# A change to a kernel

A Trainium2 kernel in raw Bass. Each change is traced through the code before it is run; then its result is given, and at the end why.

## The inputs

From the reference program:

~~~python
kernel_name = 'mk_metaformer_d1_conv_nhwc512_r4_12a823'
~~~

The reference program's inputs, by name, type and shape:

~~~text
x: float32 [2, 16, 64, 128]
L0_conv_ln_s_g: float32 [4, 128]
L0_conv_ln_s_b: float32 [4, 128]
L0_conv_w_qkv_s: float32 [4, 128, 384]
L0_conv_w_out_s: float32 [4, 128, 128]
L0_conv_b_out_s: float32 [4, 128]
L0_conv_ln_t_g: float32 [4, 128]
L0_conv_ln_t_b: float32 [4, 128]
L0_conv_w_qkv_t: float32 [4, 128, 384]
L0_conv_w_out_t: float32 [4, 128, 128]
L0_conv_b_out_t: float32 [4, 128]
L0_conv_ln_f_g: float32 [4, 128]
L0_conv_ln_f_b: float32 [4, 128]
L0_ffn_Wr: float32 [128, 8]
L0_ffn_W1: float32 [8, 128, 512]
L0_ffn_W2: float32 [8, 512, 128]
~~~

## The kernel

This version passes the check below. Parts that the changes do not touch are left out, as marked.

~~~python
from contextlib import ExitStack
import concourse.bass as bass
from concourse import mybir
ALU = mybir.AluOpType
# ... lines 5 to 10 stand in the diff
TOKENS = BATCH * TIME * PATCH
CHUNKS = TOKENS // P
HC = CHUNKS // BATCH
HT = TOKENS // BATCH
DEPTH, HEADS, DH = 4, 8, 16
PAIRS = HEADS // 2
# ... lines 17 to 22 stand in the diff
SWAP = [i ^ 1 for i in range(32)]
WQ, WK, WV, WO, GAMMA, BETA, WCOLS = 0, 128, 256, 384, 512, 513, 514
class Branch:
    def __init__(self, name, block, groups):
        self.name = name
        self.block = block
        self.blocks = P // block
        self.parts = P // block
# ... lines 31 to 34 left out
S, T, C, F, E = "s", "t", "c", "f", "e"
def layer_steps(n):
    p = n - 1
    lead = [("head", p, T, 1, 0)] if n else []
    before = [("mix", p, T, 1, 0), ("divide", p, T, 1, 0)] if n else []
    after = [("divide", p, T, 1, 1), ("out", p, T, 1, 0), ("stats", p, F, 1, 0)] if n else []
# ... lines 41 to 43 left out
    turn = [("turn", n + 1, S, 0, 0)] if n + 1 < DEPTH else []
    ahead = [("project", n + 1, S, 0, 0), ("values", n + 1, S, 0, 0)] if n + 1 < DEPTH else []
    return [
# ... lines 47 to 61 left out
        ("most", n, T, 1, 0), *turn, ("less", n, T, 1, 0), *ahead,
    ]
def all_steps():
    last = DEPTH - 1
    steps = [("stats", 0, C, 0, 0), ("stats", 0, C, 1, 0), ("normal", 0, C, 0, 0), ("stats", 0, S, 0, 0),
             ("normal", 0, C, 1, 0), ("normal", 0, S, 0, 0), ("turn", 0, S, 0, 0), ("project", 0, S, 0, 0),
             ("values", 0, S, 0, 0)]
    for n in range(DEPTH):
# ... lines 70 to 80 stand in the diff
        self.nth = nth
        self.proj, self.scores, self.turns, self.smalls = used
def numbered():
    used, seen, out = [0, 0, 0, 0], {}, {}
    for key in all_steps():
        step, kind = key[0], key[2]
        out[key] = Step(key, seen.get(step, 0), used)
        seen[step] = seen.get(step, 0) + 1
        takes = (0, 0, 2, 2 if kind == S else 4) if step == "mix" else USES.get(step, (0, 0, 0, 0))
        used = [a + b for a, b in zip(used, takes)]
    return out
STEPS = numbered()
PLAN = list(STEPS.values())
BRANCH = {S: SPATIAL, T: TEMPORAL}
def metaformer(nc, x, w_s, w_t, vec_in, rope_s, rope_t, headmask, ident_in, pairmask,
# ... lines 96 to 152 stand in the diff
        loaded = sem("loaded")
        x_loaded = [sem(f"x_loaded{i}") for i in range(BATCH)]
        ready = sem("ready")
        stat_done = sem("stat_done")
        var_ready = sem("var_ready")
# ... lines 158 to 160 left out
        turn_free = [sem(f"turn_free{i}") for i in range(2)]
        small_full = sem("small_full")
        small_free = [sem(f"small_free{i}") for i in range(2)]
# ... lines 164 to 169 left out
        score_full = sem("score_full")
        top_ready = sem("top_ready")
        score_free = sem("score_free")
# ... lines 173 to 176 left out
        mid_ready = sem("mid_ready")
        fin_step = sem("fin_step")
        res_ready = sem("res_ready")
        add_ready = sem("add_ready")
        wt_loaded = sem("wt_loaded")
# ... lines 182 to 222 stand in the diff
                sp.dma_start(half_of(x_in, half), half_of(x, half)).then_inc(x_loaded[half], 16)
            for dst, src in ((ws[:, :], w_s[0]), (ident[:, :], ident_in), (cs_s[:, :, :], rope_s),
# ... lines 225 to 230 stand in the diff
                sp.dma_start(vec[:, n % 2, :, :], vec_in[n:n + 1].broadcast_to([P, 4, P])).then_inc(vec_loaded[n % 2], 16)
                if n:
                    sp.wait_ge(small_full, STEPS["out", n - 1, T, 1, 0].smalls + 2)
                sp.dma_start(wt[:, :], w_t[n]).then_inc(wt_loaded, 16)
# ... lines 235 to 252 stand in the diff
            nc.gpsimd.memset(v_s[:, :, :, :], 0.0).then_inc(ready, 1)
            nc.gpsimd.memset(v_t[:, :, :, :], 0.0).then_inc(ready, 1)
            pool.wait_ge(ready, 1)
            for q in PLAN:
                if q.step == "stats":
                    pool.wait_ge(var_ready, q.nth + 1)
                    nc.gpsimd.tensor_tensor(rstd[:, q.nth % 4, :], veps[:, q.nth % 4, :], mhalf[:, :],
                                            ALU.pow).then_inc(rstd_ready, 1)
                elif q.step == "project":
                    for t in range(2):
                        tile = q.proj // 2 + t
                        cols = slice(q.half * HT + t * BANK, q.half * HT + (t + 1) * BANK)
                        pool.wait_ge(rope_done, 2 * tile + 1)
                        nc.gpsimd.tensor_tensor(qT[:, cols], rope1[:, (2 * tile) % 4, :], rope2[:, (2 * tile) % 4, :],
                                                ALU.add).then_inc(rope_sum, 1)
                        pool.wait_ge(rope_done, 2 * tile + 2)
                        if tile >= 2:
                            pool.wait_ge(key_ready, tile - 1)
                        nc.gpsimd.tensor_tensor(kR[:, tile % 2, :], rope1[:, (2 * tile + 1) % 4, :],
                                                rope2[:, (2 * tile + 1) % 4, :], ALU.add).then_inc(rope_sum, 1)
                elif q.step == "bias":
                    n = q.layer
                    if q.kind == S:
                        pool.wait_ge(vec_loaded[n % 2], 16 * (n // 2 + 1))
                        if q.half == 0:
                            nc.gpsimd.tensor_tensor(b_both[:, :], vec[:, n % 2, 0, :], vec[:, n % 2, 1, :],
                                                    ALU.add).then_inc(both_ready, 1)
                        pool.wait_ge(res_ready, 2 * n + q.half + 1)
                    else:
                        pool.wait_ge(mid_ready, 2 * (2 * n + q.half + 1))
                    row = 0 if q.kind == S else 3
# ... lines 284 to 289 stand in the diff
            act.wait_ge(ready, 9)
            for q in PLAN:
                if q.step == "turn":
                    if q.kind == T:
                        act.wait_ge(wt_loaded, 16 * (q.layer + 1))
                    elif q.kind == S and q.layer:
                        act.wait_ge(ws_loaded, 16 * q.layer)
                    for t in range(2):
                        u = q.turns + t
                        act.wait_ge(turn_full, u + 1)
# ... lines 300 to 305 stand in the diff
                        if q.kind == T:
                            src = src.rearrange("d (t p) -> d p t", p=PATCH)
                            dst = xnT[:, q.half * HT:(q.half + 1) * HT].rearrange("d (p t) -> d p t", t=TIME)[
                                :, :, t * 8:(t + 1) * 8]
                        nc.scalar.activation(dst, src, ACT.Identity, bias=w[:, BETA:BETA + 1],
                                             scale=w[:, GAMMA:GAMMA + 1]).then_inc(turn_free[u % 2], 1)
                elif q.step == "values":
                    br = BRANCH[q.kind]
                    v = v_s if q.kind == S else v_t
# ... lines 315 to 321 stand in the diff
                            last = nc.scalar.activation(v[rows, b0:b0 + 8, :, i * VW:i * VW + DH], src, ACT.Copy)
                        last.then_inc(small_free[u % 2], 1)
                elif q.step == "project":
                    for t in range(2):
                        tile = q.proj // 2 + t
                        cols = slice(q.half * HT + t * BANK, q.half * HT + (t + 1) * BANK)
                        act.wait_ge(rope_sum, 2 * tile + 2)
                        for e in range(2):
                            last = nc.scalar.activation(kE[:, e, cols], kR[:, tile % 2, :], ACT.Copy, scale=hmask[:, e:e + 1])
                        last.then_inc(key_ready, 1)
                elif q.step == "less":
                    i = STEPS["score", q.layer, q.kind, q.half, q.group].scores
                    for h in range(2):
                        act.wait_ge(score_free, 2 * i + h + 1)
                        p = prob[:, i % 2, :, 2 * h:2 * h + 2, :].rearrange("p g k n -> p g (k n)")
                        nc.scalar.activation(p, p, ACT.Exp, scale=SCALE).then_inc(prob_ready, 1)
                elif q.step in ("head", "mix"):
                    for k in range(2):
                        u = q.turns + k
                        act.wait_ge(turn_full, u + 1)
                        nc.scalar.activation(flat(probT[:, q.nth % 2, k + 2 * (q.step == "mix"), :, :]), turn[:, u % 2, :],
                                             ACT.Copy).then_inc(turn_free[u % 2], 1)
                elif q.step == "out":
                    for t in range(2):
                        u = q.turns + t
                        act.wait_ge(turn_full, u + 1)
                        src = turn[:, u % 2, :]
                        dst = oT[:, q.half * HT + t * BANK:q.half * HT + (t + 1) * BANK]
                        if q.kind == T:
                            src = src.rearrange("d (p t) -> d t p", t=TIME)
# ... lines 352 to 367 stand in the diff
            def turned(srcs, u):
                if u >= 2:
                    wait_read(pe, turn_free, u - 2)
                for j, src in enumerate(srcs):
                    last = nc.tensor.transpose(turn[:, u % 2, j * P:(j + 1) * P], src, ident[:, :])
                last.then_inc(turn_full, 1)
            def small_bank(u):
                if u >= 2:
                    wait_read(pe, small_free, u - 2)
                return small[:, u % 2, :]
            for q in PLAN:
# ... lines 379 to 381 left out
                if q.step == "turn":
                    normal = STEPS["normal", q.layer, q.kind, q.half, 0]
                    for t in range(2):
                        pe.wait_ge(nrm_ready, 2 * normal.nth + t + 1)
                        c0 = q.half * HC + 4 * t
                        turned([x_nrm[:, c, :] for c in range(c0, c0 + 4)], q.turns + t)
                elif q.step == "values":
                    for t in range(2):
                        bank = small_bank(q.smalls + t)
# ... lines 391 to 415 left out
                elif q.step == "score":
# ... lines 417 to 426 left out
                    for c in range(br.group_chunks):
                        chunk = q.half * HC + q.group * br.group_chunks + c
                        for b in range(br.blocks):
                            tok = chunk * P + b * n
                            for g in range(PAIRS):
                                rows = slice(32 * g, 32 * g + 32)
                                last = nc.tensor.matmul(
# ... lines 434 to 436 left out
                    last.then_inc(score_full, 1)
                elif q.step == "head":
                    i = STEPS["score", q.layer, q.kind, q.half, q.group].scores
                    pe.wait_ge(prob_ready, 2 * i + 1)
                    for k in range(2):
                        turned([prob[:, i % 2, g, k, :] for g in range(PAIRS)], q.turns + k)
                elif q.step == "mix":
                    i = STEPS["score", q.layer, q.kind, q.half, q.group].scores
                    head = STEPS["head", q.layer, q.kind, q.half, q.group]
                    values = STEPS["values", q.layer, q.kind, q.half, 0]
                    v = v_s if q.kind == S else v_t
                    def weighted(k):
# ... lines 449 to 458 stand in the diff
                            wait_read(pe, small_free, values.smalls + 1)
                        cols = bank[:, 0:16 * VW].rearrange("p (c g w) -> p c g w", c=2, g=PAIRS)
                        if q.kind == S:
                            cols = cols[:, k % 2:k % 2 + 1, :, :]
                        for b in range(br.blocks):
                            for g in range(PAIRS):
                                last = nc.tensor.matmul(
                                    cols[b * n:(b + 1) * n, :, g, :],
                                    probT[:, q.nth % 2, k, g, b * n:(b + 1) * n], v[:, blk0 + b, g, :], start=True, stop=True)
                        if full:
                            last.then_inc(small_full, 1)
# ... lines 470 to 473 left out
                    turned([prob[:, i % 2, g, 3, :] for g in range(PAIRS)], q.turns + 1)
                    weighted(2)
                    weighted(3)
                elif q.step == "out":
                    mix = STEPS["mix", q.layer, q.kind, q.half, br.groups - 1]
                    units = 2 if q.kind == S else 4
# ... lines 480 to 486 stand in the diff
                            wait_read(pe, turn_free, q.turns + 1)
                        wait_read(pe, turn_free, q.turns + t)
                        bank = small_bank(q.smalls + t)
                        for j in range(4):
                            c = q.half * HC + 4 * t + j
# ... lines 492 to 533 stand in the diff
            for br, v in ((SPATIAL, v_s), (TEMPORAL, v_t)):
                for i in range(br.parts):
                    nc.vector.memset(v[i * br.block:(i + 1) * br.block, :, :, i * VW + DH:(i + 1) * VW], 1.0).then_inc(ready, 1)
            dve.wait_ge(loaded, 16 * 7)
            moments = 0
            finals = 0
            for q in PLAN:
                if q.step == "stats":
                    if q.kind == C:
                        dve.wait_ge(x_loaded[q.half], 16)
                    if q.kind == E:
                        nc.vector.tensor_tensor(half_of(x_in, q.half), half_of(x_in, q.half), half_of(x_res, q.half),
                                                ALU.add).then_inc(add_ready, 1)
                        dve.wait_ge(add_ready, q.half + 1)
                    src = {C: x_in, S: x_res, T: x_mid, F: x_sum, E: x_in}[q.kind]
                    slot = q.nth % 4
                    for c in range(HC):
                        nc.vector.bn_stats(stats[:, c, :], src[:, q.half * HC + c, :]).then_inc(stat_done, 1)
# ... lines 552 to 559 left out
                elif q.step == "normal":
                    stat = STEPS["stats", q.layer, q.kind, q.half, 0]
                    slot = stat.nth % 4
                    src = {C: x_in, S: x_res, T: x_mid, F: x_sum, E: x_in}[q.kind]
                    dst = {C: x_res, F: x_nrm}.get(q.kind, x_nrm)
# ... lines 565 to 601 left out
                elif q.step == "most":
# ... lines 603 to 606 left out
                    nc.vector.tensor_reduce(top[:, i % 2, 0:rows],
                                            score[:, :, :].rearrange("p g (r n) -> p (g r) n", n=block_len),
                                            AX_X, ALU.max).then_inc(top_ready, 1)
                elif q.step == "less":
# ... lines 611 to 615 left out
                    for h in range(2):
                        tops = top[:, i % 2, 0:rows].rearrange("p (g r) -> p g r", g=PAIRS)[:, :, h * per // 2:(h + 1) * per // 2]
                        nc.vector.tensor_tensor(
# ... lines 619 to 621 left out
                            ALU.subtract).then_inc(score_free, 1)
                elif q.step == "divide":
                    mix = STEPS["mix", q.layer, q.kind, q.half, q.group if q.kind == S else 0]
                    first = mix.smalls + (0 if q.kind == S else 2 * q.group)
                    for z in range(2):
                        u = first + z
                        dve.wait_ge(small_full, u + 1)
# ... lines 629 to 635 stand in the diff
                    dve.wait_ge(bias_ready, STEPS["bias", q.layer, S, q.half, 0].nth + 1)
                    dve.wait_ge(both_ready, q.layer + 1)
                    for t in range(2):
                        u = q.smalls + t
                        c0 = q.half * HC + 4 * t
                        dve.wait_ge(small_full, u + 1)
                        src = small[:, u % 2, :].rearrange("p (c n) -> p c n", n=P)
                        nc.vector.tensor_tensor(x_mid[:, c0:c0 + 4, :], src, x_bias[:, c0:c0 + 4, :], ALU.add).then_inc(mid_ready, 1)
                        nc.vector.tensor_tensor(x_sum[:, c0:c0 + 4, :], src, b_both[:, None, :].broadcast_to([P, 4, P]),
                                                ALU.add).then_inc(small_free[u % 2], 1)
                    dve.wait_ge(mid_ready, 2 * (2 * q.layer + q.half + 1))
                elif q.step == "out":
                    for t in range(2):
                        u = q.smalls + t
                        c0 = q.half * HC + 4 * t
                        dve.wait_ge(small_full, u + 1)
                        z = flat(x_sum[:, c0:c0 + 4, :])
# ... lines 653 to 698 stand in the diff
    angle = (np.arange(length, dtype=np.float32)[:, None] * freq[None, :]).astype(np.float32)
    angle = np.repeat(angle, 2, axis=-1).T
    sign = np.where(np.arange(DH) % 2 == 0, -1.0, 1.0)[:, None]
    cos = np.tile(np.cos(angle.astype(np.float64)), (HEADS, 1))
    sin = np.tile(np.sin(angle.astype(np.float64)) * sign, (HEADS, 1))
# ... lines 704 to 744 left out
~~~

## The check

Each version is built for the chip and then run in the instruction-level simulator with its race detector on. The run must end, and the outputs must be finite and agree with the reference within bounds. A version can fail by a data race, a semaphore race, a deadlock, NaN or inf, wrong values, a read of memory that it has not written, or a refusal by the build. The simulator fills memory that was never written with NaN and refuses most reads of bytes that still belong to an earlier tile.

## Change 1, to the kernel above

~~~diff
--- before.py
+++ after.py
@@ -5,6 +5,7 @@
 ACT = mybir.ActivationFunctionType
 F32 = mybir.dt.float32
 BF16 = mybir.dt.bfloat16
+F32R = mybir.dt.float32r
 AX_X = mybir.AxisListType.X
 P = 128
 BATCH, TIME, PATCH = 2, 16, 64
@@ -17,6 +18,8 @@
 BANK = 512
 VW = DH + 1
 EXPERTS, FF = 8, 512
+ROUTE_OPS = 11
+ROUTE_LINKS = 2 * EXPERTS - 1 + 2 * ROUTE_OPS
 FC = FF // P
 CONV_EPS, NORM_EPS = 1e-6, 1e-5
 SCALE = DH ** -0.5
@@ -70,11 +73,12 @@
         steps += layer_steps(n)
     steps += [("stats", last, E, 0, 0), ("head", last, T, 1, 0), ("mix", last, T, 1, 0), ("divide", last, T, 1, 0),
               ("divide", last, T, 1, 1), ("normal", last, E, 0, 0), ("out", last, T, 1, 0),
-              ("stats", last, F, 1, 0), ("turn", last, E, 0, 0), ("normal", last, F, 1, 0), ("stats", last, E, 1, 0),
-              ("normal", last, E, 1, 0), ("turn", last, E, 1, 0)]
+              ("turn", last, E, 0, 0), ("stats", last, F, 1, 0), ("split", last, E, 0, 0), ("logits", last, E, 0, 0),
+              ("normal", last, F, 1, 0), ("stats", last, E, 1, 0), ("route", last, E, 0, 0),
+              ("normal", last, E, 1, 0), ("turn", last, E, 1, 0), ("split", last, E, 1, 0), ("logits", last, E, 1, 0)]
     return steps
 USES = {"project": (4, 0, 0, 0), "values": (0, 0, 0, 2), "score": (0, 1, 0, 0), "turn": (0, 0, 2, 0),
-        "head": (0, 0, 2, 0), "out": (0, 0, 2, 2)}
+        "head": (0, 0, 2, 0), "out": (0, 0, 2, 2), "logits": (0, 0, 0, 1)}
 class Step:
     def __init__(self, key, nth, used):
         self.step, self.layer, self.kind, self.half, self.group = key
@@ -96,57 +100,61 @@
                router, w1, w2, out):
     ctx = ExitStack()
     with ctx:
-        def sb(name, shape, dt=F32):
-            return ctx.enter_context(nc.sbuf_tensor(name, shape, dt))
+        def sb(name, shape, dt=F32, until=ctx):
+            return until.enter_context(nc.sbuf_tensor(name, shape, dt))
         def sem(name):
             return ctx.enter_context(nc.semaphore(name))
         x_in = sb("x_in", [P, CHUNKS, P])
-        x_res = sb("x_res", [P, CHUNKS, P])
-        x_bias = sb("x_bias", [P, CHUNKS, P])
-        x_mid = sb("x_mid", [P, CHUNKS, P])
-        x_sum = sb("x_sum", [P, CHUNKS, P])
-        x_nrm = sb("x_nrm", [P, CHUNKS, P])
         xnT = sb("xnT", [P, TOKENS])
         oT = xnT
-        qT = sb("qT", [P, TOKENS])
-        kE = sb("kE", [P, 2, TOKENS])
-        kR = sb("kR", [P, 2, BANK])
-        rope1 = sb("rope1", [P, 4, BANK])
-        rope2 = sb("rope2", [P, 4, BANK])
-        v_s = sb("v_s", [P, 32, PAIRS, 2 * VW])
-        v_t = sb("v_t", [P, 32, PAIRS, 4 * VW])
-        prob = sb("prob", [P, 2, PAIRS, 4, P])
-        probT = sb("probT", [P, 2, 4, PAIRS, P])
-        top = sb("top", [P, 2, 4 * BANK // 32])
-        den = sb("den", [P, 2, 16])
-        o_nrm = sb("o_nrm", [P, 8, 2 * P])
-        ws = sb("ws", [P, WCOLS])
-        wt = sb("wt", [P, WCOLS])
-        vec = sb("vec", [P, 2, 4, P])
-        b_both = sb("b_both", [P, P])
-        cs_s = sb("cs_s", [P, 2, PATCH])
-        cs_t = sb("cs_t", [P, 2, TIME])
-        hmask = sb("hmask", [P, 2])
+        x_hi = sb("x_hi", [P, TOKENS], F32R)
+        x_lo = sb("x_lo", [P, TOKENS], F32R)
+        w_raw = sb("w_raw", [P, 2, FF])
+        w_even = sb("w_even", [P, 2, 2, FF], F32R)
         ident = sb("ident", [P, P])
-        pmask = sb("pmask", [2, P + BANK], BF16)
-        stats = sb("stats", [P, HC, 6])
-        mv = sb("mv", [P, 4, HC, 2])
-        veps = sb("veps", [P, 4, HC])
-        rstd = sb("rstd", [P, 4, HC])
-        mhalf = sb("mhalf", [P, HC])
         rt = sb("rt", [P, EXPERTS])
-        w1_sb = qT[:, 0:2 * FF].rearrange("p (s n) -> p s n", s=2)
-        w2_sb = qT[:, 2 * FF:4 * FF].rearrange("p (s c n) -> p s c n", s=2, c=FC)
-        hid = kE[:, :, :].rearrange("p s (c n) -> p s c n", c=FC)
-        gate = sb("gate", [P, CHUNKS, 2, EXPERTS // 2])
+        gate = sb("gate", [P, EXPERTS, CHUNKS])
+        logit = sb("logit", [P, CHUNKS, EXPERTS])
         lg = sb("lg", [P, CHUNKS, EXPERTS])
         lmax = sb("lmax", [P, CHUNKS])
         lsum = sb("lsum", [P, CHUNKS])
         prb = sb("prb", [P, CHUNKS, EXPERTS])
-        above = rope1[:, 0:2, :].rearrange("p a b -> p (a b)").rearrange("p (c e f) -> p c e f", c=CHUNKS, e=EXPERTS)
-        ties = rope2[:, 0:2, :].rearrange("p a b -> p (a b)").rearrange("p (c e f) -> p c e f", c=CHUNKS, e=EXPERTS)
+        above = sb("above", [P, HC, EXPERTS, EXPERTS])
         before = sb("before", [P, EXPERTS, EXPERTS])
         rank = sb("rank", [P, CHUNKS, EXPERTS])
+        layers = ctx.enter_context(ExitStack())
+        def lb(name, shape, dt=F32):
+            return sb(name, shape, dt, layers)
+        x_res = lb("x_res", [P, CHUNKS, P])
+        x_bias = lb("x_bias", [P, CHUNKS, P])
+        x_mid = lb("x_mid", [P, CHUNKS, P])
+        x_sum = lb("x_sum", [P, CHUNKS, P])
+        x_nrm = lb("x_nrm", [P, CHUNKS, P])
+        qT = lb("qT", [P, TOKENS])
+        kE = lb("kE", [P, 2, TOKENS])
+        kR = lb("kR", [P, 2, BANK])
+        rope1 = lb("rope1", [P, 4, BANK])
+        rope2 = lb("rope2", [P, 4, BANK])
+        v_s = lb("v_s", [P, 16, PAIRS, 2 * VW])
+        v_t = lb("v_t", [P, 16, PAIRS, 4 * VW])
+        prob = lb("prob", [P, 2, PAIRS, 4, P])
+        probT = lb("probT", [P, 2, 4, PAIRS, P])
+        top = lb("top", [P, 2, 4 * BANK // 32])
+        den = lb("den", [P, 2, 16])
+        o_nrm = lb("o_nrm", [P, 4, 2 * P])
+        ws = lb("ws", [P, WCOLS])
+        wt = lb("wt", [P, WCOLS])
+        vec = lb("vec", [P, 2, 4, P])
+        b_both = lb("b_both", [P, P])
+        cs_s = lb("cs_s", [P, 2, PATCH])
+        cs_t = lb("cs_t", [P, 2, TIME])
+        hmask = lb("hmask", [P, 2])
+        pmask = lb("pmask", [2, P + BANK], BF16)
+        stats = lb("stats", [P, HC, 6])
+        mv = lb("mv", [P, 4, HC, 2])
+        veps = lb("veps", [P, 4, HC])
+        rstd = lb("rstd", [P, 4, HC])
+        mhalf = lb("mhalf", [P, HC])
         score = ctx.enter_context(nc.psum_tensor("score", [P, 4, BANK], F32))
         turn = ctx.enter_context(nc.psum_tensor("turn", [P, 2, BANK], F32))
         small = ctx.enter_context(nc.psum_tensor("small", [P, 2, BANK], F32))
@@ -182,41 +190,72 @@
         vec_loaded = [sem(f"vec_loaded{i}") for i in range(2)]
         ws_loaded = sem("ws_loaded")
         route = sem("route")
-        lg_ready = sem("lg_ready")
         lg_sub = sem("lg_sub")
         lg_exp = sem("lg_exp")
-        w_loaded = [sem(f"w_loaded{i}") for i in range(2)]
+        split_done = sem("split_done")
+        raw_loaded = sem("raw_loaded")
+        rounded = sem("rounded")
+        w_split = sem("w_split")
+        gates_turned = sem("gates_turned")
+        gates_out = sem("gates_out")
+        gates_kept = sem("gates_kept")
+        gate_loaded = [sem(f"gate_loaded{e}") for e in range(EXPERTS)]
         h_full = sem("h_full")
-        h_free = sem("h_free")
+        h_ready = sem("h_ready")
+        lo_ready = sem("lo_ready")
         y_full = sem("y_full")
-        y_free = sem("y_free")
+        y_gated = sem("y_gated")
+        y_added = sem("y_added")
+        sum_turned = sem("sum_turned")
+        out_ready = sem("out_ready")
         stored = sem("stored")
-        arrived = sem("arrived")
-        go = sem("go")
-        left = sem("left")
-        EXPERT_SEMS = [*w_loaded, h_full, h_free, y_full, y_free]
-        def turn_end(eng):
-            eng.drain().then_inc(arrived, 1)
-            eng.wait_ge(go, 1)
-            eng.drain().then_inc(left, 1)
-        def turn_clear(sp, sems, engines):
-            sp.wait_ge(arrived, engines)
-            sp.drain()
-            for s in (*sems, arrived):
-                sp.sem_clear(s)
-            sp.drain().then_inc(go, 1)
-            sp.wait_ge(left, engines)
-            sp.drain()
-            sp.sem_clear(go)
-            sp.sem_clear(left)
-            sp.drain()
         def wait_read(eng, frees, use):
             eng.wait_ge(frees[use % 2], use // 2 + 1)
         def half_of(t, half):
             return t[:, half * HC:(half + 1) * HC, :]
         def flat(ap):
             return ap.rearrange("p c n -> p (c n)")
-        block = ctx.enter_context(nc.Block())
+        def load_expert(sp, e):
+            if e:
+                sp.wait_ge(w_split, e)
+            sp.dma_start(w_raw[:, 0, :], w1[e]).then_inc(raw_loaded, 16)
+            sp.dma_start(w_raw[:, 1, :], w2[e].rearrange("p c n -> p (c n)")).then_inc(raw_loaded, 16)
+        def split_expert(pool, e, dst):
+            pool.wait_ge(raw_loaded, 32 * (e + 1))
+            nc.gpsimd.tensor_copy(dst[:, 0], w_raw[:, :, :]).then_inc(rounded, 1)
+            pool.wait_ge(rounded, e + 1)
+            nc.gpsimd.tensor_tensor(dst[:, 1], w_raw[:, :, :], dst[:, 0].bitcast(F32), ALU.subtract).then_inc(w_split, 1)
+        def exp_logits(act, half):
+            act.wait_ge(lg_sub, half + 1)
+            c = slice(half * HC, (half + 1) * HC)
+            nc.scalar.activation(prb[:, c, :], lg[:, c, :], ACT.Exp).then_inc(lg_exp, 1)
+        def route_half(dve, half, links):
+            def link(ins):
+                links[0] += 1
+                ins.then_inc(route, 1)
+                dve.wait_ge(route, links[0])
+            c = slice(half * HC, (half + 1) * HC)
+            shape = [P, HC, EXPERTS]
+            square = [P, HC, EXPERTS, EXPERTS]
+            link(nc.vector.tensor_reduce(lmax[:, c], logit[:, c, :], AX_X, ALU.max))
+            nc.vector.tensor_tensor(lg[:, c, :], logit[:, c, :], lmax[:, c, None].broadcast_to(shape),
+                                    ALU.subtract).then_inc(lg_sub, 1)
+            dve.wait_ge(lg_exp, half + 1)
+            link(nc.vector.tensor_reduce(lsum[:, c], prb[:, c, :], AX_X, ALU.add))
+            link(nc.vector.reciprocal(lmax[:, c], lsum[:, c]))
+            link(nc.vector.tensor_tensor(lg[:, c, :], prb[:, c, :], lmax[:, c, None].broadcast_to(shape), ALU.mult))
+            mine = lg[:, c, :, None].broadcast_to(square)
+            others = lg[:, c, None, :].broadcast_to(square)
+            link(nc.vector.tensor_tensor(above[:, :, :, :], others, mine, ALU.is_gt))
+            link(nc.vector.tensor_reduce(rank[:, c, :], above[:, :, :, :], AX_X, ALU.add))
+            link(nc.vector.tensor_tensor(above[:, :, :, :], others, mine, ALU.is_equal))
+            link(nc.vector.tensor_tensor(above[:, :, :, :], above[:, :, :, :],
+                                         before[:, None, :, :].broadcast_to(square), ALU.mult))
+            link(nc.vector.tensor_reduce(prb[:, c, :], above[:, :, :, :], AX_X, ALU.add))
+            link(nc.vector.tensor_tensor(rank[:, c, :], rank[:, c, :], prb[:, c, :], ALU.add))
+            link(nc.vector.tensor_scalar(rank[:, c, :], rank[:, c, :], 1.5, None, ALU.is_lt))
+            link(nc.vector.tensor_tensor(gate[:, :, c].rearrange("p e c -> p c e"), lg[:, c, :], rank[:, c, :], ALU.mult))
+        block = layers.enter_context(nc.Block())
         @block.sync
         def _(sp):
             for half in range(BATCH):
@@ -225,6 +264,7 @@
                              (cs_t[:, :, :], rope_t), (hmask[:, :], headmask), (pmask[:, :], pairmask),
                              (rt[:, :], router)):
                 sp.dma_start(dst, src).then_inc(loaded, 16)
+            load_expert(sp, 0)
             for n in range(DEPTH):
                 if n >= 2:
                     sp.wait_ge(res_ready, 2 + 2 * (n - 1))
@@ -235,18 +275,6 @@
                 if n + 1 < DEPTH:
                     sp.wait_ge(small_full, STEPS["out", n, S, 1, 0].smalls + 2)
                     sp.dma_start(ws[:, :], w_s[n + 1]).then_inc(ws_loaded, 16)
-            sp.wait_ge(score_full, STEPS["score", DEPTH - 1, T, 1, 0].scores + 1)
-            with sp.Fori(0, EXPERTS // 2) as pair:
-                for s in range(2):
-                    sp.dma_start(w1_sb[:, s, :], w1.rearrange("(q s) p n -> q s p n", s=2)[bass.ds(pair, 1), s]
-                                 .rearrange("o p n -> p (o n)")).then_inc(w_loaded[s], 16)
-                    sp.dma_start(w2_sb[:, s, :, :], w2.rearrange("(q s) p c n -> q s p c n", s=2)[bass.ds(pair, 1), s]
-                                 .rearrange("o p c n -> p (o c) n")).then_inc(w_loaded[s], 16)
-                for s in range(2):
-                    sp.wait_ge(w_loaded[s], 32)
-                turn_clear(sp, EXPERT_SEMS, 3)
-            sp.dma_start(out, x_in[:, :, :]).then_inc(stored, 16)
-            sp.wait_ge(stored, 16)
         @block.gpsimd
         def _(pool):
             nc.gpsimd.memset(mhalf[:, :], -0.5).then_inc(ready, 1)
@@ -284,6 +312,7 @@
                     nc.gpsimd.tensor_tensor(half_of(x_bias, q.half), half_of(x_res, q.half),
                                             vec[:, n % 2, row:row + 1, :].broadcast_to([P, HC, P]),
                                             ALU.add).then_inc(bias_ready, 1)
+            split_expert(pool, 0, w_even)
         @block.scalar
         def _(act):
             act.wait_ge(loaded, 16 * 7)
@@ -300,6 +329,7 @@
                         src = turn[:, u % 2, :]
                         dst = xnT[:, q.half * HT + t * BANK:q.half * HT + (t + 1) * BANK]
                         if q.kind == E:
+                            nc.scalar.activation(x_hi[:, q.half * HT + t * BANK:q.half * HT + (t + 1) * BANK], src, ACT.Copy)
                             nc.scalar.activation(dst, src, ACT.Copy).then_inc(turn_free[u % 2], 1)
                             continue
                         w = ws if q.kind == S else wt
@@ -315,7 +345,7 @@
                     for t in range(2):
                         u = q.smalls + t
                         act.wait_ge(small_full, u + 1)
-                        b0 = q.half * 16 + t * 8
+                        b0 = t * 8
                         for i in range(br.parts):
                             rows = slice(i * br.block, (i + 1) * br.block)
                             src = small[rows, u % 2, :].rearrange("p (u g d) -> p u g d", u=8, d=DH)
@@ -352,16 +382,8 @@
                             dst = oT[:, q.half * HT:(q.half + 1) * HT].rearrange("d (t p) -> d t p", p=PATCH)[
                                 :, :, t * 32:(t + 1) * 32]
                         nc.scalar.activation(dst, src, ACT.Copy).then_inc(turn_free[u % 2], 1)
-            act.wait_ge(lg_sub, 1)
-            nc.scalar.activation(prb[:, :, :], lg[:, :, :], ACT.Exp).then_inc(lg_exp, 1)
-            with act.Fori(0, EXPERTS // 2):
-                for n in range(8):
-                    if n >= 2:
-                        act.wait_ge(y_full, n - 1)
-                    for c in range(FC):
-                        act.wait_ge(h_full, n * FC + c + 1)
-                        nc.scalar.activation(hid[:, n % 2, c, :], score[:, c, :], ACT.Gelu).then_inc(h_free, 1)
-                turn_end(act)
+                elif q.step == "route":
+                    exp_logits(act, q.half)
         @block.tensor
         def _(pe):
             pe.wait_ge(loaded, 16 * 7)
@@ -449,10 +471,10 @@
                         wait_read(pe, turn_free, head.turns + k if k < 2 else q.turns + k - 2)
                         if q.kind == S:
                             unit, first, full = q.smalls + k // 2, k % 2 == 0, k % 2 == 1
-                            blk0 = (q.half * HC + q.group * 4 + k) * 2
+                            blk0 = (q.group * 4 + k) * 2
                         else:
                             unit, first, full = q.smalls + k, True, True
-                            blk0 = q.half * 16 + k * 4
+                            blk0 = k * 4
                         bank = small_bank(unit) if first else small[:, unit % 2, :]
                         if k == 0:
                             wait_read(pe, small_free, values.smalls)
@@ -480,7 +502,7 @@
                     for z in range(units - 2, units):
                         wait_read(pe, small_free, mix.smalls + z)
                     for t in range(2):
-                        turned([o_nrm[:, q.half * 4 + c // 2, (c % 2) * P:(c % 2 + 1) * P] for c in range(4 * t, 4 * t + 4)],
+                        turned([o_nrm[:, c // 2, (c % 2) * P:(c % 2 + 1) * P] for c in range(4 * t, 4 * t + 4)],
                                q.turns + t)
                     for t in range(2):
                         if q.kind == T:
@@ -492,42 +514,16 @@
                             last = nc.tensor.matmul(bank[:, j * P:(j + 1) * P], oT[:, c * P:(c + 1) * P], w[:, WO:WO + P],
                                                     start=True, stop=True)
                         last.then_inc(small_full, 1)
-            def wait_features(half):
-                q = STEPS["turn", DEPTH - 1, E, half, 0]
-                wait_read(pe, turn_free, q.turns)
-                wait_read(pe, turn_free, q.turns + 1)
-            wait_features(0)
-            wait_features(1)
-            for z in range(2):
-                wait_read(pe, small_free, STEPS["out", DEPTH - 1, T, 1, 0].smalls + z)
-            for c in range(CHUNKS):
-                last = nc.tensor.matmul(small[:, 0, c * EXPERTS:(c + 1) * EXPERTS], xnT[:, c * P:(c + 1) * P], rt[:, :],
-                                        start=True, stop=True)
-            last.then_inc(lg_ready, 1)
-            pe.wait_ge(score_free, 2 * (STEPS["score", DEPTH - 1, T, 1, 0].scores + 1))
-            pe.wait_ge(lg_sub, 1)
-            with pe.Fori(0, EXPERTS // 2):
-                def second(n):
-                    if n >= 2:
-                        pe.wait_ge(y_free, n - 1)
-                    for j in range(4):
-                        for c in range(FC):
-                            if j == 0:
-                                pe.wait_ge(h_free, n * FC + c + 1)
-                            last = nc.tensor.matmul(small[:, n % 2, j * P:(j + 1) * P], hid[:, n % 2, c, j * P:(j + 1) * P],
-                                                    w2_sb[:, n // 4, c, :], start=c == 0, stop=c == FC - 1)
-                    last.then_inc(y_full, 1)
-                for n in range(8):
-                    pe.wait_ge(w_loaded[n // 4], 32)
-                    for c in range(FC):
-                        if n >= 1:
-                            pe.wait_ge(h_free, (n - 1) * FC + c + 1)
-                        nc.tensor.matmul(score[:, c, :], w1_sb[:, n // 4, c * P:(c + 1) * P],
-                                         xnT[:, (n % 4) * BANK:(n % 4 + 1) * BANK], start=True, stop=True).then_inc(h_full, 1)
-                    if n >= 1:
-                        second(n - 1)
-                second(7)
-                turn_end(pe)
+                elif q.step == "logits":
+                    turn_step = STEPS["turn", q.layer, E, q.half, 0]
+                    for t in range(2):
+                        wait_read(pe, turn_free, turn_step.turns + t)
+                    bank = small_bank(q.smalls)
+                    for c in range(HC):
+                        last = nc.tensor.matmul(bank[:, c * EXPERTS:(c + 1) * EXPERTS],
+                                                xnT[:, (q.half * HC + c) * P:(q.half * HC + c + 1) * P], rt[:, :],
+                                                start=True, stop=True)
+                    last.then_inc(small_full, 1)
         @block.vector
         def _(dve):
             dve.wait_ge(ready, 3)
@@ -629,7 +625,7 @@
                         src = small[:, u % 2, 0:16 * VW].rearrange("p (h d) -> p h d", d=VW)
                         nc.vector.reciprocal(den[:, u % 2, :], src[:, :, DH]).then_inc(den_ready, 1)
                         dve.wait_ge(den_ready, 2 * q.nth + z + 1)
-                        nc.vector.tensor_tensor(o_nrm[:, q.half * 4 + q.group * 2 + z, :].rearrange("p (h d) -> p h d", d=DH),
+                        nc.vector.tensor_tensor(o_nrm[:, q.group * 2 + z, :].rearrange("p (h d) -> p h d", d=DH),
                                                 src[:, :, 0:DH], den[:, u % 2, :, None].broadcast_to([P, 16, DH]),
                                                 ALU.mult).then_inc(small_free[u % 2], 1)
                 elif q.step == "out" and q.kind == S:
@@ -653,46 +649,161 @@
                         nc.vector.tensor_tensor(z, small[:, u % 2, :], z, ALU.add).then_inc(small_free[u % 2], 1)
                     for t in range(2):
                         wait_read(dve, small_free, q.smalls + t)
-            chain = [0]
-            def link(ins):
-                chain[0] += 1
-                ins.then_inc(route, 1)
-                dve.wait_ge(route, chain[0])
-            link(nc.vector.memset(before[:, :, :], 0.0))
-            for e in range(1, EXPERTS):
-                last = nc.vector.memset(before[:, e, 0:e], 1.0)
-                last.then_inc(route, 1)
-                chain[0] += 1
-            dve.wait_ge(route, chain[0])
-            dve.wait_ge(lg_ready, 1)
-            logits = small[:, 0, 0:CHUNKS * EXPERTS].rearrange("p (c e) -> p c e", e=EXPERTS)
-            link(nc.vector.tensor_reduce(lmax[:, :], logits, AX_X, ALU.max))
-            nc.vector.tensor_tensor(lg[:, :, :], logits, lmax[:, :, None].broadcast_to([P, CHUNKS, EXPERTS]),
-                                    ALU.subtract).then_inc(lg_sub, 1)
-            dve.wait_ge(lg_exp, 1)
-            link(nc.vector.tensor_reduce(lsum[:, :], prb[:, :, :], AX_X, ALU.add))
-            link(nc.vector.reciprocal(lmax[:, :], lsum[:, :]))
-            link(nc.vector.tensor_tensor(lg[:, :, :], prb[:, :, :], lmax[:, :, None].broadcast_to([P, CHUNKS, EXPERTS]), ALU.mult))
-            mine = lg[:, :, :, None].broadcast_to([P, CHUNKS, EXPERTS, EXPERTS])
-            others = lg[:, :, None, :].broadcast_to([P, CHUNKS, EXPERTS, EXPERTS])
-            link(nc.vector.tensor_tensor(above, others, mine, ALU.is_gt))
-            link(nc.vector.tensor_tensor(ties, others, mine, ALU.is_equal))
-            link(nc.vector.tensor_tensor(ties, ties, before[:, None, :, :].broadcast_to([P, CHUNKS, EXPERTS, EXPERTS]), ALU.mult))
-            link(nc.vector.tensor_tensor(above, above, ties, ALU.add))
-            link(nc.vector.tensor_reduce(rank[:, :, :], above, AX_X, ALU.add))
-            link(nc.vector.tensor_scalar(rank[:, :, :], rank[:, :, :], 1.5, None, ALU.is_lt))
-            link(nc.vector.tensor_tensor(gate[:, :, :, :].rearrange("p c s q -> p c q s"), lg[:, :, :].rearrange("p c (q s) -> p c q s", s=2),
-                                         rank[:, :, :].rearrange("p c (q s) -> p c q s", s=2), ALU.mult))
-            with dve.Fori(0, EXPERTS // 2) as pair:
-                for n in range(8):
-                    dve.wait_ge(y_full, n + 1)
-                    for j in range(4):
-                        c = (n % 4) * 4 + j
-                        last = nc.vector.scalar_tensor_tensor(
-                            out=x_in[:, c, :], in0=small[:, n % 2, j * P:(j + 1) * P],
-                            scalar=gate[:, c, n // 4, bass.ds(pair, 1)], in1=x_in[:, c, :], op0=ALU.mult, op1=ALU.add)
-                    last.then_inc(y_free, 1)
-                turn_end(dve)
+                elif q.step == "split":
+                    turn_step = STEPS["turn", q.layer, E, q.half, 0]
+                    for t in range(2):
+                        wait_read(dve, turn_free, turn_step.turns + t)
+                        cols = slice(q.half * HT + t * BANK, q.half * HT + (t + 1) * BANK)
+                        nc.vector.tensor_tensor(x_lo[:, cols], xnT[:, cols], x_hi[:, cols].bitcast(F32),
+                                                ALU.subtract).then_inc(split_done, 1)
+                elif q.step == "logits":
+                    dve.wait_ge(small_full, q.smalls + 1)
+                    nc.vector.tensor_copy(logit[:, q.half * HC:(q.half + 1) * HC, :],
+                                          small[:, q.smalls % 2, 0:HC * EXPERTS].rearrange("p (c e) -> p c e", e=EXPERTS)
+                                          ).then_inc(small_free[q.smalls % 2], 1)
+                    wait_read(dve, small_free, q.smalls)
+                elif q.step == "route":
+                    for e in range(EXPERTS):
+                        if e:
+                            nc.vector.memset(before[:, e, 0:e], 1.0).then_inc(route, 1)
+                        nc.vector.memset(before[:, e, e:EXPERTS], 0.0).then_inc(route, 1)
+                    links = [2 * EXPERTS - 1]
+                    dve.wait_ge(route, links[0])
+                    route_half(dve, q.half, links)
+        layers.close()
+        w_odd = sb("w_odd", [P, 2, 2, FF], F32R)
+        hid = sb("hid", [P, FC, BANK])
+        h_hi = sb("h_hi", [P, 2, FC, BANK], F32R)
+        h_lo = sb("h_lo", [P, 2, FC, BANK], F32R)
+        gateT = sb("gateT", [P, P])
+        gates = sb("gates", [P, EXPERTS, TOKENS])
+        gated = sb("gated", [P, 2, BANK])
+        y_sum = sb("y_sum", [P, TOKENS])
+        kept = nc.dram_tensor("gates_kept", (EXPERTS * CHUNKS, P), F32).ap()
+        TILES = TOKENS // BANK
+        STEPS_E = EXPERTS * TILES
+        w_slot = (w_even, w_odd)
+        ybank = (small[:, 0, :], small[:, 1, :], turn[:, 0, :], turn[:, 1, :])
+        block = ctx.enter_context(nc.Block())
+        @block.sync
+        def _(sp):
+            load_expert(sp, 1)
+            sp.wait_ge(gates_out, 1)
+            sp.dma_start(kept, gateT[:, :]).then_inc(gates_kept, 16)
+            sp.wait_ge(gates_kept, 16)
+            for e in range(EXPERTS):
+                row = kept.rearrange("(e c) t -> e (c t)", e=EXPERTS)[e:e + 1]
+                sp.dma_start(gates[:, e, :], row.broadcast_to([P, TOKENS])).then_inc(gate_loaded[e], 16)
+            for e in range(2, EXPERTS):
+                load_expert(sp, e)
+            for t in range(TILES):
+                sp.wait_ge(out_ready, t + 1)
+                sp.dma_start(out[:, 4 * t:4 * t + 4, :], x_in[:, 4 * t:4 * t + 4, :]).then_inc(stored, 16)
+            sp.wait_ge(stored, 16 * TILES)
+        @block.gpsimd
+        def _(pool):
+            split_expert(pool, 1, w_odd)
+            for n in range(STEPS_E):
+                e, t = n // TILES, n % TILES
+                if e:
+                    cols = slice(t * BANK, (t + 1) * BANK)
+                    pool.wait_ge(y_gated, n + 1)
+                    nc.gpsimd.tensor_tensor(y_sum[:, cols], y_sum[:, cols], gated[:, n % 2, :], ALU.add).then_inc(y_added, 1)
+                if t == 0 and e and e + 1 < EXPERTS:
+                    pool.wait_ge(y_full, TILES * e)
+                    split_expert(pool, e + 1, w_slot[(e + 1) % 2])
+        @block.scalar
+        def _(act):
+            exp_logits(act, 1)
+            for n in range(STEPS_E):
+                if n == 2:
+                    act.wait_ge(gates_turned, 1)
+                    nc.scalar.activation(gateT[:, :], ybank[3][:, 0:P], ACT.Copy).then_inc(gates_out, 1)
+                if n >= 2:
+                    act.wait_ge(y_full, n - 1)
+                for c in range(FC):
+                    b = n * FC + c
+                    if n:
+                        act.wait_ge(lo_ready, b - FC + 1)
+                    act.wait_ge(h_full, b + 1)
+                    nc.scalar.activation(hid[:, c, :], score[:, c, :], ACT.Gelu)
+                    nc.scalar.activation(h_hi[:, n % 2, c, :], score[:, c, :], ACT.Gelu).then_inc(h_ready, 1)
+        @block.tensor
+        def _(pe):
+            def first(n):
+                e, t = n // TILES, n % TILES
+                w = w_slot[e % 2]
+                cols = slice(t * BANK, (t + 1) * BANK)
+                if t == 0:
+                    pe.wait_ge(w_split, e + 1)
+                if n < TILES:
+                    pe.wait_ge(split_done, t + 1)
+                for c in range(FC):
+                    if n >= 1:
+                        pe.wait_ge(h_ready, (n - 1) * FC + c + 1)
+                    m = slice(c * P, (c + 1) * P)
+                    nc.tensor.matmul(score[:, c, :], w[:, 0, 0, m], x_hi[:, cols], start=True, stop=False)
+                    nc.tensor.matmul(score[:, c, :], w[:, 0, 0, m], x_lo[:, cols], start=False, stop=False)
+                    nc.tensor.matmul(score[:, c, :], w[:, 1, 0, m], x_hi[:, cols], start=False, stop=True).then_inc(h_full, 1)
+            def second(n):
+                w = w_slot[n // TILES % 2]
+                if n >= 4:
+                    pe.wait_ge(y_gated, n - 3)
+                if n == 3:
+                    pe.wait_ge(gates_out, 1)
+                for c in range(FC):
+                    m = slice(c * P, (c + 1) * P)
+                    pe.wait_ge(h_ready, n * FC + c + 1)
+                    nc.tensor.matmul(ybank[n % 4], w[:, 0, 1, m], h_hi[:, n % 2, c, :], start=c == 0, stop=False)
+                    nc.tensor.matmul(ybank[n % 4], w[:, 1, 1, m], h_hi[:, n % 2, c, :], start=False, stop=False)
+                    pe.wait_ge(lo_ready, n * FC + c + 1)
+                    last = nc.tensor.matmul(ybank[n % 4], w[:, 0, 1, m], h_lo[:, n % 2, c, :], start=False, stop=c == FC - 1)
+                last.then_inc(y_full, 1)
+            def turn_sum(t):
+                pe.wait_ge(y_added, STEPS_E - TILES - TILES + t + 1)
+                pe.wait_ge(h_ready, STEPS_E * FC - FC + t + 1)
+                for j in range(4):
+                    c = 4 * t + j
+                    last = nc.tensor.transpose(score[:, t, j * P:(j + 1) * P], y_sum[:, c * P:(c + 1) * P], ident[:, :])
+                last.then_inc(sum_turned, 1)
+            first(0)
+            for n in range(1, STEPS_E):
+                if n == 2:
+                    pe.wait_ge(route, ROUTE_LINKS)
+                    nc.tensor.transpose(ybank[3][:, 0:P], gate[:, :, :].rearrange("p e c -> p (e c)"), ident[:, :]).then_inc(gates_turned, 1)
+                first(n)
+                second(n - 1)
+            turn_sum(0)
+            turn_sum(1)
+            second(STEPS_E - 1)
+            turn_sum(2)
+            turn_sum(3)
+        @block.vector
+        def _(dve):
+            route_half(dve, 1, [ROUTE_LINKS - ROUTE_OPS])
+            def gated_outputs(n):
+                e, t = n // TILES, n % TILES
+                cols = slice(t * BANK, (t + 1) * BANK)
+                if t == 0:
+                    dve.wait_ge(gate_loaded[e], 16)
+                if n >= TILES + 2:
+                    dve.wait_ge(y_added, n - TILES - 1)
+                dve.wait_ge(y_full, n + 1)
+                dst = y_sum[:, cols] if e == 0 else gated[:, n % 2, :]
+                nc.vector.tensor_tensor(dst, ybank[n % 4], gates[:, e, cols], ALU.mult).then_inc(y_gated, 1)
+            for n in range(STEPS_E):
+                for c in range(FC):
+                    b = n * FC + c
+                    dve.wait_ge(h_ready, b + 1)
+                    nc.vector.tensor_tensor(h_lo[:, n % 2, c, :], hid[:, c, :], h_hi[:, n % 2, c, :].bitcast(F32),
+                                            ALU.subtract).then_inc(lo_ready, 1)
+                if n:
+                    gated_outputs(n - 1)
+            gated_outputs(STEPS_E - 1)
+            for t in range(TILES):
+                dve.wait_ge(sum_turned, t + 1)
+                dst = flat(x_in[:, 4 * t:4 * t + 4, :])
+                nc.vector.tensor_tensor(dst, score[:, t, :], dst, ALU.add).then_inc(out_ready, 1)
 def rope_table(length):
     import numpy as np
     freq = (1.0 / np.float32(10000.0) ** (np.arange(0, DH, 2, dtype=np.float32) / np.float32(DH))).astype(np.float32)
~~~

### Trace

1. The hunks in order.
 - Header: adds `F32R`, `ROUTE_OPS = 11`, `ROUTE_LINKS = 2 * EXPERTS - 1 + 2 * ROUTE_OPS`.
 - Plan tail: adds `split`, `logits` and `route` steps; `USES` gives `logits` one small bank.
 - Allocation: persistent tensors under `ctx`, the rest under a nested `layers` stack; `v_s`, `v_t`, `o_nrm` halved; `above`, `logit`, `x_hi`, `x_lo`, `w_raw`, `w_even` new.
 - Semaphores: the clear protocol and `lg_ready` go; `rounded`, `w_split`, `h_ready`, `lo_ready`, `y_gated`, `y_added`, the gate semaphores and others come. Helpers `load_expert`, `split_expert`, `exp_logits`, `route_half`.
 - Engine bodies, first block: weights of expert 0, `x_hi` copies, half-sized indices, per-half logits and routing.
 - Second block after `layers.close()`: unrolled experts, `gates` through DRAM, `y_sum`, transposes back to `score`.

2. Space, in bytes per partition. Persistent: `x_in`, `xnT`, `x_hi`, `x_lo` 32768; `w_raw` 4096; `w_even` 8192; `ident` 512; `rt` 32; `gate`, `logit`, `lg`, `prb`, `rank` 2560; `lmax`, `lsum` 128; `above` 2048; `before` 256. Sum 50592. Layers: five `x_*` 40960; `qT` 8192; `kE` 16384; `kR` 4096; ropes 16384; `v_s` 8704; `v_t` 17408; `prob`, `probT` 32768; `top` 512; `den` 128; `o_nrm` 4096; `ws`, `wt` 4112; `vec` 4096; `b_both`, `cs_s`, `cs_t` 1152; `hmask` 8; `pmask` 1280; the statistics group 736. Sum 161016. Total 211608 against about 212,800 (the Trainium skill, SBUF page, about 208 KiB usable). It fits by about 1,200 bytes. The second block needs 50592 + 8192 + 8192 + 32768 + 512 + 65536 + 4096 + 8192 = 178080, which fits.

3. Do the halved `v_s`, `v_t` and `o_nrm` lose live data? ACT writes `v` at `b0 = t * 8` only after `small_full` for the values unit, and PE matmuls complete in program order. So the write is safe if the other half's `mix` comes earlier in the plan. The order inside a layer is in left-out lines and stays open. For `o_nrm`, indices `q.group * 2 + z` cover 0..3 and PE reads `c // 2` in 0..3, so the bounds hold.

4. Expert weights. `load_expert(sp, e)` waits `w_split >= e`, so `w_raw` has been fully read. Pool waits `raw_loaded >= 32 * (e + 1)`, the full count of both DMAs. For e+1 = 2, Pool waits `y_full >= 4`, so all matmuls of expert 0 on `w_even` are complete. For e+1 = 7 it waits 24. PE waits `w_split >= e + 1`. These close. Every `x_lo` half has its `split_done` wait: `pe.wait_ge(split_done, t + 1)` for tiles 0..3.

5. `above` and `before` in routing. In the first block's `route` step, e = 0 gives one memset and e = 1..7 give two each: 15 increments. `links = [2 * EXPERTS - 1]` is 15, and the wait for 15 is exact.

6. How many increments does `route_half` make? The `link(...)` calls, in order: (1) `lmax` max, (2) `lsum`, (3) `reciprocal`, (4) `lg` multiply, (5) `above` is_gt, (6) `rank` reduce, (7) `above` is_equal, (8) `above` multiply, (9) `prb` reduce, (10) `rank` add, (11) `rank` is_lt, (12) `gate` multiply. The subtraction into `lg` increments `lg_sub`, not `route`. That is 12, whereas `ROUTE_OPS` is 11. Half 0 therefore ends with `route` at 15 + 12 = 27; its own waits are correct, since the list counts from 15.

7. The second block starts with `route_half(dve, 1, [ROUTE_LINKS - ROUTE_OPS])`. `ROUTE_LINKS` is 15 + 22 = 37, so the list starts at 26. Nothing printed clears `route`; it holds 27. The first `link` issues the `lmax` reduction, which takes `route` to 28 on completion, and then waits for 27. That wait is already met. The next instruction, `tensor_tensor(lg, logit, lmax ... subtract)`, reads `lmax[:, 8:16]` with no wait covering its writer. Could queue order save it? The Trainium skill, in the VectorE page, says the DRAIN does not make a same-engine read after write safe. So this is an unordered write and read.

8. The same offset continues. After link k of half 1 the wait is for 26 + k while that link takes `route` to 27 + k. Link 3 writes `lmax` and waits 29, met by link 2; the `lg` multiply then reads `lmax` unordered. Link 7 to link 8 on `above` is the same, and so is link 11 to link 12 on `rank`.

9. The other reader of this count is PE at n == 2: `pe.wait_ge(route, ROUTE_LINKS)`, that is 37. `route` reaches 37 after link 10 of half 1; the final value is 39. The gate multiply, link 12, may still be running or not issued when PE transposes `gate[:, :, :]`. That is a second race, on SBUF between DVE and PE, over columns 8..15 of each expert.

10. Hidden tiles. `hid[:, c, :]` is rewritten after `lo_ready >= b - 3`, the subtraction of tile n-1, chunk c. `h_hi` slot n%2 is rewritten after `y_full >= n - 1`, so second(n-2) is finished. `h_lo` slot n%2 is written after `h_ready` of n, which follows that same ACT wait. Closed.

11. Outputs. Second(n) waits `y_gated >= n - 3`, so `ybank[n % 4]` has been read. `gated` at n = 6 waits `y_added >= 1`, the add for n = 4, same slot. Pool's add at n = 8 needs `y_gated >= 9`, whose DVE side waited `y_added >= 3`, which covers the add at n = 4 on the same columns. `turn_sum(t)` waits 25 + t, exactly the count after the add at n = 28 + t. `ybank[3]` used for gates is protected by `gates_out` before second(3). No cycle appears: turn_sum(1) needs only n = 29.

12. Gate layout: `gate` as (e c) gives 128 rows, `gateT` has token p in the free dimension, and `kept` viewed as e by (c t) matches `xnT` columns c * 128 + p. The `gates_kept` wait orders the DRAM write before its reads. Closed.

13. Weighing. The build and the space look sound, and no deadlock follows, since every miscounted wait is too low rather than too high. The fault met first is the unguarded `lmax` read in half 1 of routing, present on every schedule; the early PE wait for 37 is second. All `route` increments come from one in-order queue, so this shows as unordered memory accesses rather than as a contested semaphore. The forecast is a data race on `lmax` at the start of the second block.

Verdict before the run: it fails with a data race (chance of passing: 4 in 100).

### Result

The version failed with a data race.

~~~text
RaceCondition: Single-core race (core 0)
READ(lmax) without proper synchronization with prior op WRITE(lmax) which is DVE instruction #1199, but this READ is only synchronized with DVE instructions through #1198.
Prior Instruction I-9752 : DVE TensorReduce out=[dt.float32@lmax_set+8:[[16, 128], [1, 8]]] in=[dt.float32@logit_set+64:[[128, 128], [8, 8], [1, 8]]] op=AluOpType.max axis=AxisListType.X  update:S[route]++1
Current Instruction I-9754 : DVE TensorTensor wait:S[route]>=27 out=[dt.float32@lg_set+64:[[128, 128], [1, 64]]] in=[dt.float32@logit_set+64:[[128, 128], [1, 64]], dt.float32@lmax_set+8:[[16, 128], [1, 8], [0, 8]]] op=AluOpType.subtract  update:S[lg_sub]++1
~~~

## Trying a fix

Step 6 found it: `route_half` makes 12 links against `ROUTE_OPS = 11`. Half 1 therefore starts from 26 while `route` holds 27, so I-9754 waits for 27, met before I-9752 writes `lmax`. Correcting the constant also raises PE's wait on `ROUTE_LINKS` from 37 to 39.

~~~diff
--- before.py
+++ after.py
@@ -19,5 +19,5 @@
 VW = DH + 1
 EXPERTS, FF = 8, 512
-ROUTE_OPS = 11
+ROUTE_OPS = 12
 ROUTE_LINKS = 2 * EXPERTS - 1 + 2 * ROUTE_OPS
 FC = FF // P
~~~

Half 1 now counts from 39 - 12 = 27, so its first link waits for 28 and each later wait covers its own writer. PE waits for 39, the final count, so no deadlock follows and `gate` is complete. Space is unchanged. The remaining risk is a fault later in the expert block, or wrong values, that the early stop hid; the printed waits there appear to close. Chance of passing: 78 in 100.

The patched version passed the check.

The pass confirms the count of 12 and the forecast, and the first fault hid no second one that the check sees; the patched version was not run on a chip. The patch cures the fault: each wait covers its own link again, and nothing of the change is given up. Half 1 could also carry on with half 0's `links` list; PE's wait for 37 would then stay below the final count, but the `lo_ready` waits in `second(0)` already order the transpose after the last link.

## Why change 1 failed

The rule is in the Trainium skill's VectorE page: the DRAIN does not make a same-engine read after write safe. Before the change one running count, `chain[0]`, served the whole routing, so no constant had to match it.

A chip would likely be harmed: the reader is the next DVE instruction, and that page measured stale reads in such adjacent pairs.

The trace in hindsight. The forecast was right. Step 6 decided it, and step 7 named the reported pair and its wait value.

A statement in step 11 is false: "turn_sum(1) needs only n = 29". It also waits `h_ready` >= 32 * 4 - 4 + 1 + 1 = 126, a chunk of n = 31. `first(31)` is issued earlier, and ACT there needs `y_full` >= 30, given by `second(29)`, so no cycle follows.

The sums of step 2 hold, and the pass of the patched version agrees that the space suffices. Step 3 left the order of the halves open on left-out lines; that pass answers it for the checker. Step 9 is false where it calls PE's low wait a second race, and step 13 repeats it. Before the transpose at `n == 2`, PE has issued `second(0)`, which waits for `lo_ready` up to 4. Those increments come from DVE subtractions that stand behind link 12 in DVE's in-order queue, so `gate` is complete by then even with the wait for 37.

To carry over. When a constant stands for the number of increments a helper makes and seeds a later wait count, count the increments in the helper's body and compare the carried start with the value the semaphore really holds. One too few lets each later wait pass on the link before its own.
